# A change to a kernel

A Trainium2 kernel in raw Bass. Each change is traced through the code before it is run; then its result is given, and at the end why.

## The inputs

From the reference program:

~~~python
kernel_name = 'mk_gnn_preln_d1_gnn_r8_a7d820'
~~~

The reference program's inputs, by name, type and shape:

~~~text
x: float32 [18750, 64]
src: int32 [318750]
dst: int32 [318750]
edge_weight1: float32 [318750, 1]
L0_gnn_nbW0: float32 [64, 64]
L0_gnn_nbb0: float32 [64]
L0_gnn_selfW0: float32 [64, 64]
L0_gnn_selfb0: float32 [64]
L0_gnn_attW0: float32 [128, 1]
L0_gnn_attb0: float32 [1]
L0_gnn_nbW1: float32 [64, 64]
L0_gnn_nbb1: float32 [64]
L0_gnn_selfW1: float32 [64, 64]
L0_gnn_selfb1: float32 [64]
L0_gnn_attW1: float32 [128, 1]
L0_gnn_attb1: float32 [1]
~~~

## The kernel

This version passes the check below. Parts that the changes do not touch are left out, as marked.

~~~python
import concourse.bass as bass
from concourse import mybir
from contextlib import ExitStack
N, D, E = 18750, 64, 318750
P = 128
HI = -(-N // P)
NP = P * HI
CH = 8
SE = CH * P
RJ = 3
RP = -(-E // (SE * RJ))
NS = RP * RJ
NC = NS * CH
RW = RJ * SE
EP = NS * SE
PAD_ROW = NP
TABLE_ROWS = NP + P
GAMMA, ZETA = -0.45, 1.05
EPS_NOISE, EPS_DEG, EPS_LN = 1e-7, 1e-6, 1e-5
PIECES = 7
PH = HI // PIECES
PW = PH * D
ZW = TABLE_ROWS * D // P // 8
GH = 3
NG = HI // GH
assert HI % PIECES == 0 and HI % GH == 0 and NG % 2 == 1 and NS % 2 == 0
def build(nc, x, src, dst, noise, params, out):
    f32, bf16, i32, u16 = mybir.dt.float32, mybir.dt.bfloat16, mybir.dt.int32, mybir.dt.uint16
# ... lines 29 to 34 stand in the diff
    tab_d = [[nc.dram_tensor(f"tab_d{L}_{k}", (TABLE_ROWS, D), f32).ap() for k in range(CH)] for L in range(2)]
    ctx = ExitStack()
    with ctx:
        def sb(name, shape, dt):
            return ctx.enter_context(nc.sbuf_tensor(name, shape, dt))
        def sem(name):
            return ctx.enter_context(nc.semaphore(name))
        cur = sb("cur", [P, HI * D], f32)
        work = sb("work", [P, HI * D], f32)
        rowf = sb("rowf", [P, NC], f32)
        lof = sb("lof", [P, NC], f32)
        hif = sb("hif", [P, NC], f32)
        chif = sb("chif", [P, NC], f32)
        coli = sb("coli", [P, NC], i32)
        logit = sb("logit", [P, NC], f32)
        ga = sb("ga", [P, NC], f32)
        gb = sb("gb", [P, NC], f32)
        ones_lo = sb("ones_lo", [P, 2, SE], bf16)
        lo_bc = sb("lo_bc", [P, 2, SE], u16)
        row_bc = sb("row_bc", [P, 2, SE], u16)
        Z = sb("Z", [P, CH * (P + HI)], f32)
        G = sb("G", [P, 2, CH, D], f32)
        Sw = sb("Sw", [P, 2, CH, P], f32)
        Mo = sb("Mo", [P, 2, CH, D], f32)
        zero = sb("zero", [P, ZW], f32)
        iota = sb("iota", [P, HI], f32)
        pid = sb("pid", [P, 1], f32)
        trash = sb("trash", [P, 1], f32)
        ident = sb("ident", [P, P], f32)
        earlier = sb("earlier", [P, P], f32)
        W = [sb(f"W{L}", [D, 2 * D], f32) for L in range(2)]
        bias = [sb(f"bias{L}", [P, 1], f32) for L in range(2)]
        att = [sb(f"att{L}", [P, 2], f32) for L in range(2)]
        attb = [sb(f"attb{L}", [P, 1], f32) for L in range(2)]
        ab = sb("ab", [P, HI, 2], f32)
        abs3 = sb("abs3", [P, 3, 2, HI], bf16)
        abr = sb("abr", [P, 2, HI], f32)
        st = sb("st", [P, 2, PH], f32)
        eps = sb("eps", [P, 2], f32)
        dinv = sb("dinv", [P, HI], f32)
        ridx = sb("ridx", [P, 2, CH], i32)
        cidx = sb("cidx", [P, 2, CH], i32)
        cnt = sb("cnt", [P, CH], f32)
# ... lines 78 to 85 stand in the diff
        Xs = Z[:, 1536:1536 + 2 * GH * D].rearrange("p (s n) -> p s n", s=2)
        X = [work, cur]
# ... lines 88 to 94 stand in the diff
        s_split, s_tp, s_tpe = sem("s_split"), sem("s_tp"), sem("s_tpe")
        s_dve, s_v2a, s_a2v = sem("s_dve"), sem("s_v2a"), sem("s_a2v")
# ... lines 97 to 109 stand in the diff
        s_gat = [sem("s_gat0"), sem("s_gat1")]
        s_tab = [sem(f"s_tab{k}") for k in range(CH)]
        s_tl = [sem("s_tl0"), sem("s_tl1")]
        s_add, s_piece, s_outd = sem("s_add"), sem("s_piece"), [sem("s_outd0"), sem("s_outd1")]
        def wait(eng, semaphore, value):
            if not isinstance(value, int) or value > 0:
                eng.wait_ge(semaphore, value)
        def steps(eng, n, body):
            body(0)
            with eng.Fori(1, n - 1) as i:
                body(i)
            body(n - 1)
# ... lines 122 to 132 left out
        block = ctx.enter_context(nc.Block())
        @block.sync
        def _(sp):
            sp.wait_ge(s_pad, 1)
            rows_dma(sp, src, A[0].bitcast(i32), RW, E, s_row)
            sp.wait_ge(s_pad, 2)
            rows_dma(sp, dst, A[1].bitcast(i32), RW, E, s_col)
            sp.wait_ge(s_pad, 3)
            rows_dma(sp, noise.rearrange("e o -> (e o)"), A[2], RW, E, s_nz)
            for L, (nbW, nbb, selfW, selfb, attW, attbias) in enumerate(params):
                sp.dma_start(W[L][:, 0:D], nbW).then_inc(s_w, 16)
                sp.dma_start(W[L][:, D:2 * D], selfW).then_inc(s_w, 16)
                sp.dma_start(bias[L][0:D, :], nbb.rearrange("(d o) -> d o", o=1)).then_inc(s_w, 16)
                sp.dma_start(bias[L][D:P, :], selfb.rearrange("(d o) -> d o", o=1)).then_inc(s_w, 16)
                sp.wait_ge(s_pad, 4)
# ... lines 148 to 175 stand in the diff
                srcs = [tab_d[L][k][0:NP, :].rearrange("(p f) d -> p (f d)", p=P) for k in range(CH)] + [acc_d] * L
                before = 0 if L == 0 else PIECES * CH
                for i in range(PIECES):
                    for k, s_ in enumerate(srcs):
                        n = before + i * len(srcs) + k
                        if n >= before + 2:
                            sp.wait_ge(s_add, n - 1)
                        sp.dma_start(work[:, (n % 2) * PW:(n % 2 + 1) * PW], s_[:, i * PW:(i + 1) * PW]).then_inc(s_tl[n % 2], 16)
                    if L == 1:
                        sp.wait_ge(s_piece, i + 1)
                        o = work[:, (2 + i % 2) * PW:(3 + i % 2) * PW]
                        a, b = i * PW, (i + 1) * PW
                        full = N // HI
                        tail = (N - full * HI) * D
                        ov = out.rearrange("n d -> (n d)")
                        main = ov[0:full * HI * D].rearrange("(p f) -> p f", f=HI * D)
                        cut = full // 16 * 16
                        sp.dma_start(main[0:cut, a:b], o[0:cut, :]).then_inc(s_outd[i % 2], 16)
                        sp.dma_start(main[cut:full, a:b], o[cut:full, :]).then_inc(s_outd[i % 2], 16)
                        w = min(b, tail) - a
                        if w > 0:
                            sp.dma_start(ov[full * HI * D + a:full * HI * D + a + w].rearrange("(o f) -> o f", o=1), o[full:full + 1, 0:w]).then_inc(s_outd[i % 2], 16)
            for i in (PIECES - 2, PIECES - 1):
                sp.wait_ge(s_outd[i % 2], stored(i))
        @block.gpsimd
        def _(pool):
            pool.iota(iota[:, :], [[1, HI]], base=0, channel_multiplier=0, allow_small_or_imprecise_dtypes=True).then_inc(s_const, 1)
            pool.iota(pid[:, :], [[0, 1]], base=0, channel_multiplier=1, allow_small_or_imprecise_dtypes=True).then_inc(s_const, 1)
            pool.iota(trash[:, :], [[0, 1]], base=NP, channel_multiplier=1, allow_small_or_imprecise_dtypes=True).then_inc(s_const, 1)
            pool.memset(ident[:, :], 0.0).then_inc(s_const, 1)
            pool.memset(earlier[:, :], 1.0).then_inc(s_const, 1)
            pool.memset(zero[:, :], 0.0).then_inc(s_const, 1)
            pool.memset(eps[:, 0:1], EPS_LN).then_inc(s_const, 1)
            pool.memset(eps[:, 1:2], EPS_DEG).then_inc(s_const, 1)
            pool.wait_ge(s_const, 8)
            pool.affine_select(out=ident[:, :], in_=ident[:, :], compare_op=ALU.not_equal, fill=1.0, base=0,
# ... lines 212 to 237 stand in the diff
        def _(act):
            def clear_tables(L):
                for k in range(CH):
                    t = tab_d[L][k].rearrange("(p r) d -> p (r d)", p=P)
                    for i in range(8):
                        act.dma_start(t[:, i * ZW:(i + 1) * ZW], zero[:, :]).then_inc(s_zero[L], 16)
            act.wait_ge(s_const, 8)
            clear_tables(0)
            act.wait_ge(s_v2a, 1)
            act.activation(logit[:, :], ga[:, :], ACT.Ln).then_inc(s_a2v, 1)
            act.activation(gb[:, :], ga[:, :], ACT.Ln, bias=1.0, scale=-1.0).then_inc(s_a2v, 1)
            for p_ in range(PIECES):
# ... lines 250 to 255 stand in the diff
                    n = L * NG + g
                    hT = Z[0:D, slot * 384:(slot + 1) * 384]
                    rT = Z[:, 768 + slot * 384:768 + (slot + 1) * 384]
                    act.wait_ge(s_T, n + 1)
                    act.activation(hT, psG[0:D, slot, 0:384], ACT.Copy).then_inc(s_hT, 1)
                    act.wait_ge(s_mm, n + 1)
                    wait(act, s_sm, n - 1)
                    act.activation(rT, psG[:, 2 + slot, 0:384], ACT.Relu, bias=bias[L][:, 0:1]).then_inc(s_rT, 1)
                def pair(i):
                    for s in range(2):
# ... lines 266 to 285 stand in the diff
            def link(ins):
                chained[0] += 1
                ins.then_inc(s_dve, 1)
                dve.wait_ge(s_dve, chained[0])
            dve.memset(A[0].bitcast(i32), PAD_ROW).then_inc(s_pad, 1)
            dve.memset(A[1].bitcast(i32), N - 1).then_inc(s_pad, 1)
            dve.memset(A[2], 0.5).then_inc(s_pad, 1)
            dve.memset(att[0][:, :], 0.0)
            dve.memset(att[1][:, :], 0.0).then_inc(s_pad, 1)
            def split(a, q, r):
                link(dve.tensor_scalar(q.bitcast(i32), a, 1.0 / HI, None, ALU.mult))
                link(dve.tensor_copy(q, q.bitcast(i32)))
                link(dve.scalar_tensor_tensor(r, q, -float(HI), a, ALU.mult, ALU.add))
                link(dve.scalar_tensor_tensor(q, r, 0.0, q, ALU.is_lt, ALU.subtract))
                link(dve.scalar_tensor_tensor(q, r, float(HI), q, ALU.is_ge, ALU.subtract))
                link(dve.scalar_tensor_tensor(a, q, -float(HI), a, ALU.mult, ALU.add))
            dve.wait_ge(s_row, 48)
            link(dve.tensor_copy(A[0], A[0].bitcast(i32)))
            dve.tensor_copy(U[0], A[0]).then_inc(s_u16, 1)
            split(A[0], B[0], B[2])
# ... lines 306 to 311 stand in the diff
            dve.tensor_copy(B[2][:, 0:1], B[2][:, 0:1]).then_inc(s_split, 1)
            dest = [lof, hif, rowf, chif, gb]
            n = 0
            for a, d in enumerate(dest):
                dv = d[:, :].rearrange("q (p j k) -> q j k p", j=RJ, k=CH)
# ... lines 317 to 324 stand in the diff
            dve.wait_ge(s_tpe, n)
            link(dve.scalar_tensor_tensor(coli[:, :], rowf[:, :], float(HI), chif[:, :], ALU.mult, ALU.add))
            link(dve.scalar_tensor_tensor(rowf[:, :], lof[:, :], float(HI), hif[:, :], ALU.mult, ALU.add))
# ... lines 328 to 333 stand in the diff
            dve.wait_ge(s_const, 10)
            for p_ in range(PIECES):
                def piece(t):
                    return t[:, p_ * PW:(p_ + 1) * PW].rearrange("p (h d) -> p h d", d=D)
                sq = Z[:, 0:PW].rearrange("p (h d) -> p h d", d=D)
                s0, s1 = st[:, 0, :], st[:, 1, :]
                link(dve.tensor_reduce(s0, piece(cur), AX.X, ALU.add))
                link(dve.tensor_scalar(s1, s0, 1.0 / D, None, ALU.mult))
                link(dve.tensor_tensor(piece(work), piece(cur), s1.unsqueeze(2).to_broadcast([P, PH, D]), ALU.subtract))
                link(dve.tensor_tensor(sq, piece(work), piece(work), ALU.mult))
                dve.tensor_reduce(s0, sq, AX.X, ALU.add).then_inc(s_v2a, 1)
                dve.wait_ge(s_a2v, 3 + p_)
                link(dve.reciprocal(s0, s1))
                link(dve.tensor_tensor(piece(work), piece(work), s0.unsqueeze(2).to_broadcast([P, PH, D]), ALU.mult))
                link(dve.tensor_scalar(piece(work), piece(work), 0.0, None, ALU.max))
                link(dve.tensor_tensor(piece(cur), piece(cur), piece(work), ALU.add))
            dve.sem_inc(s_acc, 1)
            for L in range(2):
                base = L * NS
                def stage(g, slot):
                    wait(dve, s_T, L * NG + g - 1)
                    dve.tensor_copy(Xs[:, slot, :], X[L][:, bass.ds(g * (GH * D), GH * D)]).then_inc(s_stg, 1)
                def node_group(g, slot):
                    n = L * NG + g
                    dve.wait_ge(s_sm, n + 1)
                    dve.tensor_copy(ab[:, bass.ds(g * GH, GH), :], psG[:, 4 + slot, 0:2 * GH].rearrange("p (h t) -> p h t", t=2)).then_inc(s_ab, 1)
                def pair(i):
                    for s in range(2):
                        stage(i * 2 + s, s)
                    for s in range(2):
                        node_group(i * 2 + s, s)
                steps(dve, NG // 2, pair)
# ... lines 366 to 371 stand in the diff
                link(dve.tensor_copy(abs3[:, 1, :, :], abr[:, :, :]))
                link(dve.tensor_tensor(abr[:, :, :], abr[:, :, :], abs3[:, 1, :, :], ALU.subtract))
                dve.tensor_copy(abs3[:, 2, :, :], abr[:, :, :]).then_inc(s_abs, 1)
                def one_hot(t, i):
                    dve.wait_ge(s_lo[t], (base + i + 1) * 16)
                    wait(dve, s_g[t], base + i)
                    dve.tensor_scalar(ones_lo[:, t, :], lo_bc[:, t, :], pid[:, 0:1], None, ALU.is_equal).then_inc(s_oh[t], 1)
                def select(t, i):
                    dve.wait_ge(s_g[t], base + i + 1)
                    wait(dve, s_sel[t], base + i)
                    for k in range(CH):
                        c = i * CH + k
                        ins = dve.scalar_tensor_tensor(
                            junk[t][:, k, :], iota[:, :], (hif, chif)[t][:, bass.ds(c, 1)],
                            psG[:, 3 * t + k // 3, (k % 3) * HI:(k % 3 + 1) * HI], ALU.is_equal, ALU.mult,
                            accum_out=(ga, gb)[t][:, bass.ds(c, 1)])
                    ins.then_inc(s_sel[t], 1)
                def gather(i, last=False):
                    one_hot(1, i)
                    select(0, i)
# ... lines 392 to 425 stand in the diff
                        wait(dve, s_idx, base + t)
                        dve.wait_ge(s_rb[h], ((base // 2) + i + 1) * 16)
                        for k in range(CH):
                            dve.scalar_tensor_tensor(junk2[:, k, :], row_bc[:, h, k * P:(k + 1) * P], rowf[:, bass.ds(c + k, 1)],
                                                     earlier[:, :], ALU.is_equal, ALU.mult, accum_out=cnt[:, k:k + 1])
                        for k in range(CH):
                            wait(dve, s_tab[k], (base + t - 1) * 16)
                        dve.tensor_copy(cidx[:, h, :], coli[:, bass.ds(c, CH)])
                        dve.tensor_scalar(dtmp[:, :], rowf[:, bass.ds(c, CH)], -1.0, trash[:, 0:1], ALU.mult, ALU.add).then_inc(s_cnt, 1)
                        dve.wait_ge(s_cnt, (base + t) * 2 + 1)
# ... lines 436 to 447 stand in the diff
                    S = work[:, (2 + p_ % 2) * PW:(3 + p_ % 2) * PW]
                    if L == 1 and p_ >= 2:
                        dve.wait_ge(s_outd[p_ % 2], stored(p_ - 2))
                    for k in range(parts):
                        n = before + p_ * parts + k
                        dve.wait_ge(s_tl[n % 2], 16 * (n // 2 + 1))
                        T = work[:, (n % 2) * PW:(n % 2 + 1) * PW]
                        if k == 0:
                            ins = dve.tensor_copy(S, T)
                        else:
                            ins = dve.tensor_tensor(S, S, T, ALU.add)
                        ins.then_inc(s_add, 1)
                        dve.wait_ge(s_add, n + 1)
                        if k == CH - 1:
                            Sv = S.rearrange("p (h d) -> p h d", d=D)
                            dv = dinv[:, p_ * PH:(p_ + 1) * PH].unsqueeze(2).to_broadcast([P, PH, D])
# ... lines 464 to 472 left out
        def _(pe):
# ... lines 474 to 476 left out
            for a in (B[0], A[0], B[1], A[1], A[2]):
                for j in range(RJ):
                    for kk in range(2):
                        if n >= 6:
                            pe.wait_ge(s_tpe, n - 5)
                        for k in range(4):
                            f = (j * CH + kk * 4 + k) * P
                            ins = pe.transpose(psG[:, n % 6, k * RP:(k + 1) * RP], a[:, f:f + P], ident[0:RP, 0:RP])
# ... lines 485 to 490 stand in the diff
                    for s in range(slots):
                        g = i * 2 + s
                        pe.wait_ge(s_stg, L * NG + g + 1)
                        for b in range(GH):
                            ins = pe.transpose(psG[0:D, s, b * P:(b + 1) * P], Xs[:, s, b * D:(b + 1) * D], ident[:, :])
                        ins.then_inc(s_T, 1)
                    for s in range(slots):
                        n = L * NG + i * 2 + s
                        pe.wait_ge(s_hT, n + 1)
                        wait(pe, s_rT, n - 1)
                        pe.matmul(psG[:, 2 + s, 0:384], W[L][:, :], Z[0:D, s * 384:(s + 1) * 384], start=True, stop=True).then_inc(s_mm, 1)
                    for s in range(slots):
                        n = L * NG + i * 2 + s
                        pe.wait_ge(s_rT, n + 1)
                        wait(pe, s_ab, n - 1)
                        rT = Z[:, 768 + s * 384:768 + (s + 1) * 384]
                        for b in range(GH):
                            ins = pe.matmul(psG[:, 4 + s, 2 * b:2 * b + 2], rT[:, b * P:(b + 1) * P], att[L][:, :], start=True, stop=True)
                        ins.then_inc(s_sm, 1)
                steps(pe, NG // 2, pair)
                pair(NG // 2, 1)
                pe.wait_ge(s_abs, L + 1)
                def gather(i):
                    for t in range(2):
                        pe.wait_ge(s_oh[t], base + i + 1)
                        wait(pe, s_sel[t], base + i)
                        for k in range(CH):
                            for m in range(3):
# ... lines 519 to 542 stand in the diff
    import numpy as _np
    import concourse.bacc as _bacc
    from concourse import mybir as _mybir
    from concourse.bass_utils import run_bass_kernel_spmd as _run
    nc = _bacc.Bacc("TRN2", target_bir_lowering=False, num_devices=1)
    arrays, args = {}, []
    for name in _INS:
        a = _np.ascontiguousarray(inputs[name])
        arrays[f"in_{name}_dram"] = a
        args.append(nc.dram_tensor(f"in_{name}_dram", a.shape, _mybir.dt.from_np(a.dtype), kind="ExternalInput").ap())
    out = nc.dram_tensor("out_0_dram", (N, D), _mybir.dt.float32, kind="ExternalOutput").ap()
# ... lines 554 to 556 left out
~~~

## The check

Each version is built for the chip and then run in the instruction-level simulator with its race detector on. The run must end, and the outputs must be finite and agree with the reference within bounds. A version can fail by a data race, a semaphore race, a deadlock, NaN or inf, wrong values, a read of memory that it has not written, or a refusal by the build. The simulator fills memory that was never written with NaN and refuses most reads of bytes that still belong to an earlier tile.

## Change 1, to the kernel above

~~~diff
--- before.py
+++ after.py
@@ -29,6 +29,9 @@
     ALU, ACT, AX = mybir.AluOpType, mybir.ActivationFunctionType, mybir.AxisListType
     row_d = nc.dram_tensor("row_d", (EP,), u16).ap()
     rlo_d = nc.dram_tensor("rlo_d", (EP,), u16).ap()
+    crel_d = nc.dram_tensor("crel_d", (EP,), u16).ap()
+    base_d = nc.dram_tensor("base_d", (NS,), i32).ap()
+    b_d = [nc.dram_tensor(f"b_d{L}", (NP, 1), f32).ap() for L in range(2)]
     clo_d = nc.dram_tensor("clo_d", (EP,), u16).ap()
     acc_d = nc.dram_tensor("acc_d", (P, HI * D), f32).ap()
     y_d = [nc.dram_tensor(f"y_d{L}", (NP, D), f32).ap() for L in range(2)]
@@ -78,8 +81,14 @@
         dtmp = sb("dtmp", [P, CH], f32)
         psG = ctx.enter_context(nc.psum_tensor("psG", [P, 6, 512], f32))
         psR = ctx.enter_context(nc.psum_tensor("psR", [P, 512], f32))
-        OA = Z[:, 0:CH * P].rearrange("p (k n) -> p k n", k=CH)
-        OB = Z[:, CH * P:CH * (P + HI)].rearrange("p (k n) -> p k n", k=CH)
+        bt = sb("bt", [P, HI], f32)
+        bw = sb("bw", [P, 2], f32)
+        yw = sb("yw", [P, 2, D], f32)
+        bases = sb("bases", [1, NS], i32)
+        span = sb("span", [P, 3, RJ], f32)
+        wide = sb("wide", [P, 2], f32)
+        local = sb("local", [P, 1], i32)
+        OC = Z[:, 0:2 * SE].rearrange("p (h n) -> p h n", h=2)
         junk = [t.rearrange("p (k n) -> p k n", k=CH) for t in
                 (Sw[:, :, :, :].rearrange("p a k n -> p (a k n)")[:, 0:CH * HI], Z[:, 0:CH * HI])]
         junk2 = sb("junk2", [P, CH, P], f32)
@@ -88,7 +97,10 @@
         Y = [cur, work]
         A = [work[0:RP, i * RW:(i + 1) * RW] for i in range(3)]
         B = [cur[0:RP, i * RW:(i + 1) * RW] for i in range(3)]
-        U = [t[0:RP, 0:RW // 2].bitcast(u16) for t in (logit, ga, gb)]
+        U = [t[0:RP, 0:RW // 2].bitcast(u16) for t in (logit, ga, gb, rowf)]
+        OB = [t[:, 0:2 * CH * HI].rearrange("p (h k n) -> p h k n", h=2, k=CH) for t in Y]
+        OAw = [t[:, 2400:2400 + 2 * SE].rearrange("p (h k n) -> p h k n", h=2, k=CH) for t in Y]
+        OA = [t[:, 4480:4480 + SE].bitcast(bf16).rearrange("p (h k n) -> p h k n", h=2, k=CH) for t in Y]
         s_pad, s_const, s_w, s_x = sem("s_pad"), sem("s_const"), sem("s_w"), sem("s_x")
         s_row, s_col, s_nz = sem("s_row"), sem("s_col"), sem("s_nz")
         s_u16, s_scr = sem("s_u16"), sem("s_scr")
@@ -97,13 +109,18 @@
         s_acc, s_accd = sem("s_acc"), sem("s_accd")
         s_stg = sem("s_stg")
         s_T, s_hT, s_mm, s_rT, s_sm, s_ab = (sem(n) for n in ("s_T", "s_hT", "s_mm", "s_rT", "s_sm", "s_ab"))
-        s_abs = sem("s_abs")
+        s_abs, s_mask = sem("s_abs"), sem("s_mask")
         s_lo = [sem("s_lo_r"), sem("s_lo_c")]
         s_oh = [sem("s_oh_r"), sem("s_oh_c")]
         s_g = [sem("s_g_r"), sem("s_g_c")]
         s_sel = [sem("s_sel_r"), sem("s_sel_c")]
+        s_ob = sem("s_ob")
         s_oab, s_acm, s_R = sem("s_oab"), sem("s_acm"), sem("s_R")
         s_y, s_yd = sem("s_y"), sem("s_yd")
+        s_oaw = sem("s_oaw")
+        s_span, s_wide, s_local, s_basd, s_bases, s_bt, s_btd = (sem(n) for n in ("s_span", "s_wide", "s_local", "s_basd", "s_bases", "s_bt", "s_btd"))
+        s_rl, s_cb, s_bw, s_cb2, s_yw = ([sem(f"{n}{h}") for h in range(2)] for n in ("s_rl", "s_cb", "s_bw", "s_cb2", "s_yw"))
+        s_oc, s_ge, s_gev = sem("s_oc"), sem("s_ge"), sem("s_gev")
         s_zero = [sem("s_zero0"), sem("s_zero1")]
         s_rb = [sem("s_rb0"), sem("s_rb1")]
         s_cnt, s_idx, s_sw, s_pm, s_mo = (sem(n) for n in ("s_cnt", "s_idx", "s_sw", "s_pm", "s_mo"))
@@ -148,28 +165,67 @@
                 sp.dma_start(att[L][0:D, 0:1], attW[0:D, :]).then_inc(s_w, 16)
                 sp.dma_start(att[L][D:P, 1:2], attW[D:2 * D, :]).then_inc(s_w, 16)
                 sp.dma_start(attb[L][:, :], attbias.rearrange("(a o) -> a o", o=1).to_broadcast([P, 1])).then_inc(s_w, 16)
-            for n, d in enumerate((row_d, rlo_d, clo_d)):
+            for n, (d, u) in enumerate(((row_d, U[0]), (rlo_d, U[1]), (crel_d, U[3]), (clo_d, U[2]))):
                 sp.wait_ge(s_u16, n + 1)
-                sp.dma_start(d.rearrange("(p f) -> p f", p=RP), U[n]).then_inc(s_scr, 16)
+                sp.dma_start(d.rearrange("(p f) -> p f", p=RP), u).then_inc(s_scr, 16)
+            sp.wait_ge(s_span, 1)
+            sp.dma_start(base_d.rearrange("(p j) -> p j", p=RP), span[0:RP, 2, :].bitcast(i32)).then_inc(s_basd, 16)
+            sp.wait_ge(s_basd, 16)
+            sp.dma_start(bases[:, :], base_d.rearrange("(o n) -> o n", o=1)).then_inc(s_bases, 16)
             sp.wait_ge(s_split, 4)
             rows_dma(sp, xv, cur, HI * D, N * D, s_x)
             sp.wait_ge(s_acc, 1)
             sp.dma_start(acc_d, cur[:, :]).then_inc(s_accd, 16)
-            sp.wait_ge(s_scr, 48)
+            sp.wait_ge(s_scr, 64)
+            sp.wait_ge(s_bases, 16)
+            sp.wait_ge(s_local, 1)
+            is_local = sp.value_load(local[0:1, 0:1], min_val=0, max_val=1)
+            def window(t):
+                return sp.value_load(bases[0:1, bass.ds(t, 1)], min_val=0, max_val=NP - P)
+            def spread(d, t):
+                return d[bass.ds(t * SE, SE)].rearrange("(o f) -> o f", o=1).to_broadcast([P, SE])
             for L in range(2):
                 base = L * NS
+                sp.wait_ge(s_bt, L + 1)
+                sp.dma_start(b_d[L].rearrange("(p f) o -> p (f o)", p=P), bt[:, :]).then_inc(s_btd, 16)
+                sp.wait_ge(s_btd, 16 * (L + 1))
                 def load_lo(i):
                     for t, d in enumerate((rlo_d, clo_d)):
                         wait(sp, s_oh[t], base + i)
                         sp.dma_start(lo_bc[:, t, :], d[bass.ds(i * SE, SE)].rearrange("(o f) -> o f", o=1).to_broadcast([P, SE])).then_inc(s_lo[t], 16)
-                steps(sp, NS, load_lo)
+                def load_lo_local(i):
+                    for h in range(2):
+                        t = i * 2 + h
+                        wait(sp, s_oh[0], base + t - 1)
+                        sp.dma_start(lo_bc[:, h, :], spread(rlo_d, t)).then_inc(s_rl[h], 16)
+                        wait(sp, s_oh[1], base + t - 1)
+                        sp.dma_start(row_bc[:, h, :], spread(crel_d, t)).then_inc(s_cb[h], 16)
+                        wait(sp, s_g[1], base + t - 1)
+                        sp.dma_start(bw[:, h:h + 1], b_d[L][bass.ds(window(t), P), :]).then_inc(s_bw[h], 16)
+                with sp.If(is_local):
+                    steps(sp, NS // 2, load_lo_local)
+                with sp.Else():
+                    steps(sp, NS, load_lo)
                 sp.wait_ge(s_y, L + 1)
                 sp.dma_start(y_d[L].rearrange("(p f) d -> p (f d)", p=P), Y[L][:, :]).then_inc(s_yd, 16)
                 def load_row(i):
                     for h in range(2):
                         wait(sp, s_sw, base + i * 2 + h - 1)
                         sp.dma_start(row_bc[:, h, :], row_d[bass.ds((i * 2 + h) * SE, SE)].rearrange("(o f) -> o f", o=1).to_broadcast([P, SE])).then_inc(s_rb[h], 16)
-                steps(sp, NS // 2, load_row)
+                def load_row_local(i):
+                    for h in range(2):
+                        t = i * 2 + h
+                        wait(sp, s_sw, base + t - 1)
+                        sp.dma_start(row_bc[:, h, :], spread(row_d, t)).then_inc(s_rb[h], 16)
+                        wait(sp, s_oc, base + t - 1)
+                        sp.dma_start(lo_bc[:, h, :], spread(crel_d, t)).then_inc(s_cb2[h], 16)
+                        wait(sp, s_ge, base + t - 1)
+                        sp.dma_start(yw[:, h, :], y_d[L][bass.ds(window(t), P), :]).then_inc(s_yw[h], 16)
+                sp.wait_ge(s_yd, 16 * (L + 1))
+                with sp.If(is_local):
+                    steps(sp, NS // 2, load_row_local)
+                with sp.Else():
+                    steps(sp, NS // 2, load_row)
                 for k in range(CH):
                     sp.wait_ge(s_tab[k], 16 * NS * (L + 1))
                 sp.wait_ge(s_yd, 16 * (L + 1))
@@ -212,26 +268,42 @@
                                pattern=[[-1, P]], channel_multiplier=1).then_inc(s_const, 1)
             pool.affine_select(out=earlier[:, :], in_=earlier[:, :], compare_op=ALU.is_gt, fill=0.0, base=0,
                                pattern=[[-1, P]], channel_multiplier=1).then_inc(s_const, 1)
+            pool.wait_ge(s_span, 2)
+            pool.partition_all_reduce(wide[:, 1:2], wide[:, 0:1], P, bass.bass_isa.ReduceOp.max).then_inc(s_wide, 1)
+            pool.wait_ge(s_local, 1)
+            is_local = pool.value_load(local[0:1, 0:1], min_val=0, max_val=1)
             for L in range(2):
                 base = L * NS
                 pool.wait_ge(s_yd, 16 * (L + 1))
                 pool.wait_ge(s_zero[L], 16 * CH * 8)
+                def add_messages(i, h):
+                    t = i * 2 + h
+                    pool.wait_ge(s_mo, base + t + 1)
+                    for k in range(CH):
+                        wait(pool, s_tab[k], (base + t) * 16)
+                        pool.nop(nofuse=True)
+                        pool.indirect_dma_start(
+                            out=tab_d[L][k], out_offset=bass.IndirectOffsetOnAxis(ap=ridx[:, h, k:k + 1], axis=0),
+                            in_=Mo[:, h, k, :], in_offset=None, compute_op=ALU.add).then_inc(s_tab[k], 16)
+                def body_local(i):
+                    for h in range(2):
+                        pool.wait_ge(s_idx, base + i * 2 + h + 1)
+                        add_messages(i, h)
                 def body(i):
                     for h in range(2):
                         t = i * 2 + h
                         pool.wait_ge(s_idx, base + t + 1)
                         wait(pool, s_pm, base + t - 1)
+                        pool.nop(nofuse=True)
                         for k in range(CH):
                             pool.indirect_dma_start(
                                 out=G[:, h, k, :], out_offset=None, in_=y_d[L],
                                 in_offset=bass.IndirectOffsetOnAxis(ap=cidx[:, h, k:k + 1], axis=0)).then_inc(s_gat[h], 16)
-                        pool.wait_ge(s_mo, base + t + 1)
-                        for k in range(CH):
-                            wait(pool, s_tab[k], (base + t) * 16)
-                            pool.indirect_dma_start(
-                                out=tab_d[L][k], out_offset=bass.IndirectOffsetOnAxis(ap=ridx[:, h, k:k + 1], axis=0),
-                                in_=Mo[:, h, k, :], in_offset=None, compute_op=ALU.add).then_inc(s_tab[k], 16)
-                steps(pool, NS // 2, body)
+                        add_messages(i, h)
+                with pool.If(is_local):
+                    steps(pool, NS // 2, body_local)
+                with pool.Else():
+                    steps(pool, NS // 2, body)
             for k in range(CH):
                 pool.wait_ge(s_tab[k], 16 * NS * 2)
         @block.scalar
@@ -250,6 +322,8 @@
                 act.wait_ge(s_v2a, 2 + p_)
                 act.activation(st[:, 1, :], st[:, 0, :], ACT.Sqrt, bias=eps[:, 0:1], scale=1.0 / D).then_inc(s_a2v, 1)
             act.wait_ge(s_w, 16 * 14)
+            act.wait_ge(s_local, 1)
+            is_local = act.value_load(local[0:1, 0:1], min_val=0, max_val=1)
             for L in range(2):
                 base = L * NS
                 def node_group(g, slot):
@@ -266,20 +340,50 @@
                         node_group(i * 2 + s, s)
                 steps(act, NG // 2, pair)
                 node_group(NG - 1, 0)
+                def col_values(i):
+                    for h in range(2):
+                        t = i * 2 + h
+                        act.wait_ge(s_g[1], base + t + 1)
+                        act.activation(gb[:, bass.ds(t * CH, CH)], psR[:, h * CH:(h + 1) * CH], ACT.Copy).then_inc(s_sel[1], 1)
+                with act.If(is_local):
+                    steps(act, NS // 2, col_values)
+                with act.Else():
+                    act.nop()
                 act.wait_ge(s_v2a, 2 + PIECES + 2 * L)
                 act.activation(gb[:, :], ga[:, :], ACT.Sigmoid).then_inc(s_a2v, 1)
+                act.wait_ge(s_mask, L + 1)
+                def weigh(i):
+                    for h in range(2):
+                        t = i * 2 + h
+                        act.wait_ge(s_oab, base + t + 1)
+                        wait(act, s_acm, base + t - 1)
+                        for k in range(CH):
+                            act.activation(OAw[L][:, h, k, :], OA[L][:, h, k, :], ACT.Copy,
+                                           scale=ga[:, bass.ds(t * CH + k, 1)]).then_inc(s_oaw, 1)
+                steps(act, NS // 2, weigh)
                 act.wait_ge(s_v2a, 3 + PIECES + 2 * L)
                 act.activation(dinv[:, :], abr[:, 0, :], ACT.Sqrt).then_inc(s_a2v, 1)
                 if L == 0:
                     clear_tables(1)
+                def messages(i, h):
+                    t = i * 2 + h
+                    act.wait_ge(s_pm, base + t + 1)
+                    for k in range(CH):
+                        wait(act, s_tab[k], (base + t - 1) * 16)
+                    act.activation(Mo[:, h, :, :].rearrange("p k d -> p (k d)"), psG[:, h, :], ACT.Copy).then_inc(s_mo, 1)
                 def body(i):
                     for h in range(2):
-                        t = i * 2 + h
-                        act.wait_ge(s_pm, base + t + 1)
-                        for k in range(CH):
-                            wait(act, s_tab[k], (base + t - 1) * 16)
-                        act.activation(Mo[:, h, :, :].rearrange("p k d -> p (k d)"), psG[:, h, :], ACT.Copy).then_inc(s_mo, 1)
-                steps(act, NS // 2, body)
+                        messages(i, h)
+                def body_local(i):
+                    for h in range(2):
+                        act.wait_ge(s_ge, base + i * 2 + h + 1)
+                        wait(act, s_pm, base + i * 2 + h - 1)
+                        act.activation(G[:, h, :, :].rearrange("p k d -> p (k d)"), psG[:, 2 + h, :], ACT.Copy).then_inc(s_gev, 1)
+                        messages(i, h)
+                with act.If(is_local):
+                    steps(act, NS // 2, body_local)
+                with act.Else():
+                    steps(act, NS // 2, body)
         @block.vector
         def _(dve):
             chained = [0]
@@ -306,6 +410,16 @@
             dve.tensor_copy(U[1], B[0]).then_inc(s_u16, 1)
             dve.wait_ge(s_col, 48)
             link(dve.tensor_copy(A[1], A[1].bitcast(i32)))
+            cols = A[1].rearrange("p (j e) -> p j e", j=RJ)
+            link(dve.memset(wide[:, :], 0.0))
+            link(dve.tensor_reduce(span[0:RP, 0, :], cols, AX.X, ALU.min))
+            link(dve.tensor_scalar(span[0:RP, 0, :], span[0:RP, 0, :], float(NP - P), None, ALU.min))
+            link(dve.tensor_reduce(span[0:RP, 1, :], cols, AX.X, ALU.max))
+            link(dve.tensor_tensor(span[0:RP, 1, :], span[0:RP, 1, :], span[0:RP, 0, :], ALU.subtract))
+            dve.tensor_copy(span[0:RP, 2, :].bitcast(i32), span[0:RP, 0, :]).then_inc(s_span, 1)
+            dve.tensor_reduce(wide[0:RP, 0:1], span[0:RP, 1, :], AX.X, ALU.max).then_inc(s_span, 1)
+            dve.tensor_tensor(U[3].rearrange("p (j e) -> p j e", j=RJ), cols, span[0:RP, 0, :].unsqueeze(2).to_broadcast([RP, RJ, SE]), ALU.subtract).then_inc(s_u16, 1)
+            dve.wait_ge(s_u16, 3)
             split(A[1], B[1], B[2])
             dve.tensor_copy(U[2], B[1]).then_inc(s_u16, 1)
             dve.wait_ge(s_nz, 48)
@@ -317,8 +431,8 @@
                 for j in range(RJ):
                     for kk in range(2):
                         dve.wait_ge(s_tp, n + 1)
-                        if a == 4 and j == 0 and kk == 0:
-                            dve.wait_ge(s_scr, 48)
+                        if a == 2 and j == 0 and kk == 0:
+                            dve.wait_ge(s_scr, 64)
                         dve.tensor_copy(dv[:, j, 4 * kk:4 * kk + 4, :],
                                         psG[:, n % 6, 0:4 * RP].rearrange("q (k p) -> q k p", k=4)).then_inc(s_tpe, 1)
                         n += 1
@@ -328,6 +442,10 @@
             dve.tensor_scalar(ga[:, :], gb[:, :], EPS_NOISE, 1.0 - EPS_NOISE, ALU.max, ALU.min).then_inc(s_v2a, 1)
             dve.wait_ge(s_a2v, 2)
             link(dve.tensor_tensor(logit[:, :], logit[:, :], gb[:, :], ALU.subtract))
+            dve.wait_ge(s_wide, 1)
+            dve.tensor_scalar(local[:, :], wide[:, 1:2], float(P - 1), None, ALU.is_le).then_inc(s_local, 1)
+            dve.wait_ge(s_local, 1)
+            is_local = dve.value_load(local[0:1, 0:1], min_val=0, max_val=1)
             link(dve.memset(cur[96:P, :], 0.0))
             dve.sem_inc(s_split, 3)
             dve.wait_ge(s_x, 48)
@@ -366,6 +484,7 @@
                 stage(NG - 1, 0)
                 node_group(NG - 1, 0)
                 dve.wait_ge(s_ab, NG * (L + 1))
+                dve.tensor_copy(bt[:, :], ab[:, :, 1]).then_inc(s_bt, 1)
                 abv = ab[:, :, :].rearrange("p h t -> p t h")
                 link(dve.tensor_copy(abs3[:, 0, :, :], abv))
                 link(dve.tensor_tensor(abr[:, :, :], abv, abs3[:, 0, :, :], ALU.subtract))
@@ -392,34 +511,65 @@
                     if not last:
                         one_hot(0, i + 1)
                     select(1, i)
-                one_hot(0, 0)
-                with dve.Fori(0, NS - 1) as i:
-                    gather(i)
-                gather(NS - 1, True)
+                def row_one_hot(i, h):
+                    dve.wait_ge(s_rl[h], (base // 2 + i + 1) * 16)
+                    wait(dve, s_g[0], base + i * 2 + h - 1)
+                    dve.tensor_scalar(ones_lo[:, h, :], lo_bc[:, h, :], pid[:, 0:1], None, ALU.is_equal).then_inc(s_oh[0], 1)
+                def gather_local(i, last=False):
+                    for h in range(2):
+                        t = i * 2 + h
+                        if not (last and h == 1):
+                            row_one_hot(i + h, 1 - h)
+                        dve.wait_ge(s_cb[h], (base // 2 + i + 1) * 16)
+                        wait(dve, s_g[1], base + t - 1)
+                        dve.tensor_scalar(OC[:, h, :], row_bc[:, h, :], pid[:, 0:1], None, ALU.is_equal).then_inc(s_oh[1], 1)
+                        dve.wait_ge(s_g[0], base + t + 1)
+                        wait(dve, s_sel[0], base + t)
+                        for k in range(CH):
+                            c = t * CH + k
+                            ins = dve.scalar_tensor_tensor(
+                                junk[0][:, k, :], iota[:, :], hif[:, bass.ds(c, 1)],
+                                psG[:, 3 * h + k // 3, (k % 3) * HI:(k % 3 + 1) * HI], ALU.is_equal, ALU.mult,
+                                accum_out=ga[:, bass.ds(c, 1)])
+                        ins.then_inc(s_sel[0], 1)
+                with dve.If(is_local):
+                    row_one_hot(0, 0)
+                    gather_local(0)
+                    with dve.Fori(1, NS // 2 - 1) as i:
+                        gather_local(i)
+                    gather_local(NS // 2 - 1, True)
+                with dve.Else():
+                    one_hot(0, 0)
+                    with dve.Fori(0, NS - 1) as i:
+                        gather(i)
+                    gather(NS - 1, True)
+                dve.wait_ge(s_sel[0], base + NS)
                 dve.wait_ge(s_sel[1], base + NS)
                 link(dve.scalar_tensor_tensor(ga[:, :], ga[:, :], attb[L][:, 0:1], gb[:, :], ALU.add, ALU.add))
                 dve.tensor_tensor(ga[:, :], ga[:, :], logit[:, :], ALU.add).then_inc(s_v2a, 1)
                 dve.wait_ge(s_a2v, 3 + PIECES + 2 * L)
                 link(dve.tensor_scalar(ga[:, :], gb[:, :], ZETA - GAMMA, GAMMA, ALU.mult, ALU.add))
-                link(dve.tensor_scalar(ga[:, :], ga[:, :], 0.0, 1.0, ALU.max, ALU.min))
+                dve.tensor_scalar(ga[:, :], ga[:, :], 0.0, 1.0, ALU.max, ALU.min).then_inc(s_mask, 1)
+                dve.wait_ge(s_mask, L + 1)
+                if L == 0:
+                    dve.wait_ge(s_accd, 16)
                 def scatter(i):
-                    for k in range(CH):
-                        n = (base + i) * CH + k
-                        c = i * CH + k
-                        wait(dve, s_acm, n - CH + 1)
-                        dve.tensor_scalar(OA[:, k, :], iota[:, 0:P], lof[:, bass.ds(c, 1)], ga[:, bass.ds(c, 1)], ALU.is_equal, ALU.mult)
-                        dve.tensor_scalar(OB[:, k, :], iota[:, :], hif[:, bass.ds(c, 1)], None, ALU.is_equal).then_inc(s_oab, 1)
-                steps(dve, NS, scatter)
+                    for h in range(2):
+                        t = i * 2 + h
+                        wait(dve, s_acm, base + t - 1)
+                        dve.tensor_tensor(OA[L][:, h, :, :], iota[:, 0:P].unsqueeze(1).to_broadcast([P, CH, P]),
+                                          lof[:, bass.ds(t * CH, CH)].unsqueeze(2).to_broadcast([P, CH, P]), ALU.is_equal).then_inc(s_oab, 1)
+                        dve.tensor_tensor(OB[L][:, h, :, :], iota[:, :].unsqueeze(1).to_broadcast([P, CH, HI]),
+                                          hif[:, bass.ds(t * CH, CH)].unsqueeze(2).to_broadcast([P, CH, HI]), ALU.is_equal).then_inc(s_ob, 1)
+                steps(dve, NS // 2, scatter)
                 dve.wait_ge(s_R, L + 1)
                 dve.tensor_scalar(abr[:, 0, :], psR[:, 0:HI], EPS_DEG, None, ALU.add).then_inc(s_v2a, 1)
                 dve.wait_ge(s_a2v, 4 + PIECES + 2 * L)
                 link(dve.reciprocal(abr[:, 1, :], dinv[:, :]))
                 link(dve.tensor_scalar(dinv[:, :], abr[:, 1, :], 0.0, 10.0, ALU.max, ALU.min))
-                if L == 0:
-                    dve.wait_ge(s_accd, 16)
                 dve.tensor_tensor(Y[L][:, :].rearrange("p (h d) -> p h d", d=D), X[L][:, :].rearrange("p (h d) -> p h d", d=D),
                                   dinv[:, :].unsqueeze(2).to_broadcast([P, HI, D]), ALU.mult).then_inc(s_y, 1)
-                def body(i):
+                def body(i, by_window):
                     for h in range(2):
                         t = i * 2 + h
                         c = t * CH
@@ -436,12 +586,19 @@
                         dve.scalar_tensor_tensor(dtmp[:, :], cnt[:, :], 1.0, dtmp[:, :], ALU.min, ALU.mult).then_inc(s_cnt, 1)
                         dve.wait_ge(s_cnt, (base + t) * 2 + 2)
                         dve.tensor_tensor(ridx[:, h, :], dtmp[:, :], rowf[:, bass.ds(c, CH)], ALU.add).then_inc(s_idx, 1)
+                        if by_window:
+                            dve.wait_ge(s_cb2[h], (base // 2 + i + 1) * 16)
+                            wait(dve, s_ge, base + t - 1)
+                            dve.tensor_scalar(OC[:, h, :], lo_bc[:, h, :], pid[:, 0:1], None, ALU.is_equal).then_inc(s_oc, 1)
                         wait(dve, s_pm, base + t - 1)
                         for k in range(CH):
                             ins = dve.tensor_scalar(Sw[:, h, k, :], row_bc[:, h, k * P:(k + 1) * P], rowf[:, bass.ds(c + k, 1)],
                                                     ga[:, bass.ds(c + k, 1)], ALU.is_equal, ALU.mult)
                         ins.then_inc(s_sw, 1)
-                steps(dve, NS // 2, body)
+                with dve.If(is_local):
+                    steps(dve, NS // 2, lambda i: body(i, True))
+                with dve.Else():
+                    steps(dve, NS // 2, lambda i: body(i, False))
                 parts = CH + L
                 before = 0 if L == 0 else PIECES * CH
                 for p_ in range(PIECES):
@@ -485,6 +642,8 @@
                         ins.then_inc(s_tp, 1)
                         n += 1
             pe.wait_ge(s_w, 16 * 14)
+            pe.wait_ge(s_local, 1)
+            is_local = pe.value_load(local[0:1, 0:1], min_val=0, max_val=1)
             for L in range(2):
                 base = L * NS
                 def pair(i, slots=2):
@@ -519,24 +678,60 @@
                                 ins = pe.matmul(psG[:, 3 * t + k // 3, (k % 3) * HI:(k % 3 + 1) * HI],
                                                 ones_lo[:, t, k * P:(k + 1) * P], abs3[:, m, t, :], start=m == 0, stop=m == 2)
                         ins.then_inc(s_g[t], 1)
-                steps(pe, NS, gather)
+                def gather_local(i):
+                    for h in range(2):
+                        t = i * 2 + h
+                        pe.wait_ge(s_oh[0], base + t + 1)
+                        wait(pe, s_sel[0], base + t - 1)
+                        for k in range(CH):
+                            for m in range(3):
+                                ins = pe.matmul(psG[:, 3 * h + k // 3, (k % 3) * HI:(k % 3 + 1) * HI],
+                                                ones_lo[:, h, k * P:(k + 1) * P], abs3[:, m, 0, :], start=m == 0, stop=m == 2)
+                        ins.then_inc(s_g[0], 1)
+                        pe.wait_ge(s_oh[1], base + t + 1)
+                        pe.wait_ge(s_bw[h], (base // 2 + i + 1) * 16)
+                        wait(pe, s_sel[1], base + t - 1)
+                        for k in range(CH):
+                            ins = pe.matmul(psR[:, h * CH + k:h * CH + k + 1], OC[:, h, k * P:(k + 1) * P], bw[:, h:h + 1], start=True, stop=True)
+                        ins.then_inc(s_g[1], 1)
+                with pe.If(is_local):
+                    steps(pe, NS // 2, gather_local)
+                with pe.Else():
+                    steps(pe, NS, gather)
+                pe.wait_ge(s_sel[1], base + NS)
                 pe.matmul(psR[:, 0:HI], zero[:, 0:P], zero[:, 0:HI], start=True, stop=False)
                 def scatter(i):
-                    for k in range(CH):
-                        pe.wait_ge(s_oab, (base + i) * CH + k + 1)
-                        pe.matmul(psR[:, 0:HI], OA[:, k, :], OB[:, k, :], start=False, stop=False).then_inc(s_acm, 1)
-                steps(pe, NS, scatter)
+                    for h in range(2):
+                        t = i * 2 + h
+                        pe.wait_ge(s_ob, base + t + 1)
+                        for k in range(CH):
+                            pe.wait_ge(s_oaw, (base + t) * CH + k + 1)
+                            ins = pe.matmul(psR[:, 0:HI], OAw[L][:, h, k, :], OB[L][:, h, k, :], start=False, stop=False)
+                        ins.then_inc(s_acm, 1)
+                steps(pe, NS // 2, scatter)
                 pe.matmul(psR[:, 0:HI], zero[:, 0:P], zero[:, 0:HI], start=False, stop=True).then_inc(s_R, 1)
-                def body(i):
-                    for h in range(2):
-                        t = i * 2 + h
+                def body(i, by_window):
+                    for h in range(2):
+                        t = i * 2 + h
+                        if by_window:
+                            pe.wait_ge(s_oc, base + t + 1)
+                            pe.wait_ge(s_yw[h], (base // 2 + i + 1) * 16)
+                            wait(pe, s_gev, base + t - 1)
+                            for k in range(CH):
+                                ins = pe.matmul(psG[:, 2 + h, k * D:(k + 1) * D], OC[:, h, k * P:(k + 1) * P], yw[:, h, :], start=True, stop=True)
+                            ins.then_inc(s_ge, 1)
+                            pe.wait_ge(s_gev, base + t + 1)
+                        else:
+                            pe.wait_ge(s_gat[h], (base // 2 + i + 1) * 16 * CH)
                         pe.wait_ge(s_sw, base + t + 1)
-                        pe.wait_ge(s_gat[h], (base // 2 + i + 1) * 16 * CH)
                         wait(pe, s_mo, base + t - 1)
                         for k in range(CH):
                             ins = pe.matmul(psG[:, h, k * D:(k + 1) * D], Sw[:, h, k, :], G[:, h, k, :], start=True, stop=True)
                         ins.then_inc(s_pm, 1)
-                steps(pe, NS // 2, body)
+                with pe.If(is_local):
+                    steps(pe, NS // 2, lambda i: body(i, True))
+                with pe.Else():
+                    steps(pe, NS // 2, lambda i: body(i, False))
 _PARAMS = ['nbW', 'nbb', 'selfW', 'selfb', 'attW', 'attb']
 _INS = ['x', 'src', 'dst', 'edge_weight1'] + [f'L0_gnn_{p}{L}' for L in range(2) for p in _PARAMS]
 def kernel(**inputs):
~~~

### Trace

1. Hunks in order.
 - New DRAM `crel_d`, `base_d`, `b_d`.
 - New SBUF `bt`, `bw`, `yw`, `bases`, `span`, `wide`, `local`. `OC` is in Z[0:2048]. `OB` and `OA` move from Z into `Y[L]`, where `OAw` is new, and `U[3]` is in `rowf`.
 - New semaphores.
 - sync: fourth scratch store, base table, local loaders.
 - gpsimd: all-reduce, If/Else around the gathers.
 - scalar: `col_values`, `weigh`, `body_local`.
 - vector: spans, local flag, `gather_local`, whole-step scatter, `by_window`.
 - tensor: `gather_local` into psR columns, scatter waits, `by_window` into psG banks 2 and 3.

2. Space. RP=104, NS=312, NC=2496, HI=147. Old bytes per partition:
 - cur and work 75264, eight NC arrays 79872, three u16/bf16 buffers 12288.
 - Z 8800, G 4096, Sw 8192, Mo 4096, zero 4736, junk2 4096.
 - iota 588, pid and trash 8, ident and earlier 1024, W 1024, bias/att/attb 32.
 - ab 1176, abs3 1764, abr 1176, st/eps/dinv 764, index and count tiles 192.
 These make 209188. The additions are 588+8+512+1248+36+8+4=2404, giving 211592. Rounding each to 32 bytes adds 472, so 212064 against about 208 KiB. It fits narrowly, as far as the printed allocations show.

3. Scratch aliasing. `U[3]` needs 1536 words of rowf's 2496. Vector increments s_u16 for U0, U1, U3, U2 in that order, and sync stores them in the same order. rowf is next written at a==2, behind `dve.wait_ge(s_scr, 64)`; gb follows at a==4. All four stores must land first, and sync needs only s_u16 values 1 to 4, which precede a==2. `dve.wait_ge(s_u16, 3)` keeps `split(A[1]...)` off the subtract's input.

4. Spans. `cols` is [104,3,1024]; step t = 3p+j, matching both `base_d`'s "(p j)" and the "q (p j k)" layout. Bases are clamped to 18688, so the window ends at 18816 = NP. The padding column 18749 is relative 61 there. `wide` is cleared on all 128 partitions before the reduce fills 104, so the all-reduce reads nothing unwritten. Sync stores span[2] after s_span 1 and reloads `bases` after s_basd 16. Every engine waits s_local before its `value_load`.

5. Does `bt` carry the right value? Node p*147+h has its column-side attention value at ab[p,h,1]; `b_d` "(p f) o" gives that node order. Sync waits s_bt, stores, and waits s_btd before any window load. Overwriting bt at L=1 follows s_rl (or s_lo) loads which came after s_btd, so the old store has finished.

6. Gather loaders, L=0. t=0 and t=1 wait nothing. t=2 waits s_oh[0]>=1, s_oh[1]>=1 and s_g[1]>=1, exactly the readers of slot 0. t=311 waits 310 for slot 1, last used at t=309. At L=1, t=0 waits 311 and sync has already waited all s_tab, which lie after the last message step; lo_bc's and row_bc's message readers are therefore done. Each slot has its own DMA semaphore and a reissue follows the consumer, so no two in-flight loads share one.

7. Vector gather. `row_one_hot(0,0)`, then h=0 prepares (i,1) and h=1 prepares (i+1,0); the last call skips t=312. The counts reach 312 one-hots per layer. ones_lo[h] waits s_g[0]>=base+t-1, OC[h] waits s_g[1]>=base+t-1. psG banks 3h to 3h+2 alternate; tensor waits s_sel[0]>=base+t-1 before reuse. Could this stall? At t=0 vector gives oh[0]=1, 2 and oh[1]=1, tensor gives g[0]=1, g[1]=1, scalar gives sel[1]=1; t=1 proceeds, and t=311 has all it needs.

8. psR during the gather. Tensor writes `psR[:, h * CH + k:...]` for t after `wait(pe, s_sel[1], base + t - 1)`. At t=1 that is 0, so scalar's read of columns 0:8 (t=0) is not ordered with tensor's write of columns 8:16. The bytes are disjoint, but psR is one 2 KiB bank. The Trainium skill's PSUM page says two engines on the same bank and quadrant at once collide even at disjoint columns. What separates them? After s_g[1] for t, tensor runs 24 bf16 matmuls of 147 columns into psG for t+1 before touching psR. That is above 1 µs even when warm, while an eight-column ACTIVATE takes about 0.2 µs by the ScalarE page. Overlap in time is thus unlikely, but no semaphore forbids it. A check by bank and ordering would object; one by bytes or by actual overlap would not. This stays open as the main risk.

9. Is psR right otherwise? Each column is a start/stop matmul, so clearing bits never hurts a finished value. `pe.wait_ge(s_sel[1], base + NS)` precedes the zeroing matmul. Vector waits both s_sel totals before summing ga and gb.

10. Scatter. OB spans 0:2352, OAw 2400:4448, OA 4480:5504, disjoint in 9408 words. L=0 uses cur, released by `dve.wait_ge(s_accd, 16)`; X[0] is work. L=1 uses work, while X[1] is cur; the piece loads there were consumed through s_tl. For t, vector waits s_acm>=base+t-1, scalar waits s_oab, tensor waits s_ob and s_oaw=(base+t)*8+k+1. The t-2 matmuls followed scalar's reads of OA, so the reuse of OA is covered too. Copy with a per-partition scale reads ga after s_mask. Y is overwritten only after s_R.

11. Messages. t=0: vector writes OC after s_cb2, tensor fills psG bank 2 after s_yw, scalar copies to G and increments s_gev, tensor waits it and s_sw, writes bank 0, and scalar sends Mo. t=2 waits s_ge, s_gev, s_pm and s_mo of at least 1. Banks 0/1 and 2/3 differ per slot. Each 8*64=512 words fills one bank. The wait order is acyclic: vector's Sw for t needs only s_pm t-1. yw reads y_d after s_yd.

12. `stage` and node_group write Z[0:1920] at L=1 after the table loads, which follow all s_tab and so every OC read. In the other direction, OC's first write follows s_ab=49(L+1), after all rT reads. That pair is ordered.

13. s_oaw ends at 4992 and the semaphore total is about 86. Operands are legal: scalar reads PSUM, gpsimd touches no PSUM, tensor writes PSUM. `value_load` at a register offset cannot be judged from the printed lines; the Trainium skill does not say.

14. Forecast. All byte-level hazards and counts close. The riskiest new access is scalar's read of psR beside tensor's write of the other eight columns: s_sel[1] closes it by column, and the 24 matmuls separate it in time, though not by order. A pass is more likely than not, with a bank conflict the foremost alternative.

Verdict before the run: it passes the check (chance of passing: 62 in 100).

### Result

The version failed with a data race.

~~~text
PsumBankConflict: PSUM bank conflict (core 0): PE WRITE(psR) and the earlier Activation READ(psR) both use PSUM bank 6, partitions 0-31, and nothing orders them: the earlier instruction is Activation instruction #172 and engine PE is only synchronized with Activation instructions through #171.
Prior Instruction I-2640 : ACT Activation wait:S[s_g_c]>=1 out=[dt.float32@gb_set:[[2496, 128], [1, 8]]] in=[dt.float32@psR_set:[[512, 128], [1, 8]], 0, 1, 0] func=ActivationFunctionType.Copy  update:S[s_sel_c]++1
Current Instruction I-7122 :  PE Matmult wait:S[s_bw1]>=16 out=[dt.float32@psR_set+8:[[512, 128], [1, 1]]] in=[dt.float32@bw_set+1:[[2, 128], [1, 1]], dt.float32@Z_set+1024:[[2200, 128], [1, 128]]] start_tensor_calc=True stop_tensor_calc=True tile_size=(128, 128) tile_position=(0, 0) 
~~~

## Trying a fix

Step 8 found this fault: the PE write at psR+8, waiting s_bw1, is t=1, and the Activation read of psR columns 0:8 is t=0, both in bank 6. The wait `base + t - 1` is one short; tensor must await the previous step's read.

~~~diff
--- before.py
+++ after.py
@@ -691,5 +691,5 @@
                         pe.wait_ge(s_oh[1], base + t + 1)
                         pe.wait_ge(s_bw[h], (base // 2 + i + 1) * 16)
-                        wait(pe, s_sel[1], base + t - 1)
+                        wait(pe, s_sel[1], base + t)
                         for k in range(CH):
                             ins = pe.matmul(psR[:, h * CH + k:h * CH + k + 1], OC[:, h, k * P:(k + 1) * P], bw[:, h:h + 1], start=True, stop=True)
~~~

Before writing psR for t, tensor now waits until scalar has finished reading t-1. Scalar's read of t-1 needs only the earlier s_g[1], so no cycle arises, and the layer total stays base + NS. The psG banks of the row gather and the messages alternate per slot, each behind its reader's count. The remaining risk is a second fault in the later new phases that this early stop hid, in the scatter or the message window. Chance of passing: 77 in 100.

The patched version passed the check.

The run confirms the one-line repair on the simulator; the patched version was not run on a chip. It cures the fault: every `psR` write of the column gather now follows scalar's read of the step before. It gives up the one-step lag between tensor and scalar there, which a shared bank cannot allow. The printed allocations take seven of eight PSUM banks, so a bank for each slot is another place to mend.

## Why change 1 failed

The rule is the message's own, same bank and partitions with nothing ordering the two accesses. The Trainium skill's PSUM page agrees: a TensorE write and a ScalarE read on one bank and quadrant collide even at disjoint columns. Before the change the column values went to `psG` behind `wait(pe, s_sel[t], base + i)`, a full step, and `psR` held only the accumulation, read after `s_R`.

On a chip the hazard is real, but the 24 `psG` matmuls issued between usually separate the accesses in time; whether they overlap is not run, so harm is unclear.

The trace in hindsight. Step 8 found the pair and the rule, then left it open by estimating time, 24 matmuls against a short ACTIVATE. It allowed for a check that goes by bytes or by actual overlap, though the stated check has a race detector, and a bank shared by two accesses that nothing orders already decided the case. The estimate also took scalar to start as soon as `s_g[1]` rises, which no line guarantees. The patched version differs only in that wait, and it passed.

Step 14's "`s_sel[1]` closes it by column" holds for the bytes of each slot but leaves the hazard open, because the PSUM page says to guard by bank and quadrant.

Step 11's "needs only `s_pm` t-1" is too narrow: in the same trip vector first passes waits on `s_rb`, `s_tab`, `s_cb2` and `s_ge`, though none of them closes a cycle. Step 12's claim that table loads follow every OC read does hold.

To carry over. When a change double-buffers by columns inside one PSUM bank, on the same quadrants, and two different engines access the slots, test each wait as if both slots were the same address: a wait that lags one step does not order one engine's access to a slot with the other engine's access to the other slot, and elapsed time between them is not an order.
